# A change to a kernel

A Trainium2 kernel in raw Bass. Each change is traced through the code before it is run; then its result is given, and at the end why.

## The inputs

From the reference program:

~~~python
kernel_name = 'mk_gps_d2_gnn_r8_ede1a0'
~~~

The reference program's inputs, by name, type and shape:

~~~text
x: float32 [384, 1024]
src: int32 [12288]
dst: int32 [12288]
edge_type_5: int32 [12288]
L0_gnn_edge_type_weights: float32 [4]
L0_gnn_wq: float32 [1024, 1024]
L0_gnn_bq: float32 [1024]
L0_gnn_wk: float32 [1024, 1024]
L0_gnn_bk: float32 [1024]
L0_gnn_wv: float32 [1024, 1024]
L0_gnn_bv: float32 [1024]
L0_gnn_wiq: float32 [1024, 1024]
L0_gnn_biq: float32 [1024]
L0_gnn_wik: float32 [1024, 1024]
L0_gnn_bik: float32 [1024]
L0_gnn_wiv: float32 [1024, 1024]
L0_gnn_biv: float32 [1024]
L0_gnn_wo: float32 [1024, 1024]
L0_gnn_bo: float32 [1024]
L0_mix_beta: float32 [16]
L0_mix_Wq: float32 [1024, 1024]
L0_mix_bq: float32 [1024]
L0_mix_Wk: float32 [1024, 1024]
L0_mix_bk: float32 [1024]
L0_mix_Wv: float32 [1024, 1024]
L0_mix_bv: float32 [1024]
L0_mix_Wo: float32 [1024, 1024]
L0_mix_bo: float32 [1024]
L0_ffn_wqkv: float32 [24, 1024]
L0_ffn_w1: float32 [8, 704, 1024]
L0_ffn_w2: float32 [8, 1024, 352]
L1_gnn_W: float32 [1024, 1024]
L1_gnn_a: float32 [1, 2048]
L1_mix_W_Q: float32 [1024, 1024]
L1_mix_W_K: float32 [1024, 1024]
L1_mix_W_V: float32 [1024, 1024]
L1_mix_W_fc: float32 [1024, 1024]
L1_mix_gamma: float32 [1024]
L1_mix_beta: float32 [1024]
L1_ffn_centroids: float32 [8, 1024]
L1_ffn_w1: float32 [8, 1024, 512]
L1_ffn_b1: float32 [8, 512]
L1_ffn_w2: float32 [8, 512, 1024]
L1_ffn_b2: float32 [8, 1024]
L1_ffn_gamma: float32 [8, 1024]
L1_ffn_beta: float32 [8, 1024]
~~~

## The kernel

This version passes the check below. Parts that the changes do not touch are left out, as marked.

~~~python
from contextlib import ExitStack
import numpy as np
import concourse.bass as bass
from concourse import mybir
F32 = mybir.dt.float32
F16 = mybir.dt.float16
BF16 = mybir.dt.bfloat16
I32 = mybir.dt.int32
U32 = mybir.dt.uint32
ALU = mybir.AluOpType
ACT = mybir.ActivationFunctionType
AX = mybir.AxisListType
P = 128
N = 384
NB = N // P
D = 1024
KB = D // P
HEADS = 16
DH = D // HEADS
# ... lines 20 to 26 left out
NE = 8
F1 = 512
FB1 = F1 // P
SLOTS = 8
# ... lines 31 to 34 left out
CH_O = CH_B + 24
CH_L1 = CH_O + 16
# ... lines 37 to 40 left out
LAST = F0 - 2 * P
# ... lines 42 to 68 left out
PR_KV = 2 * NB
PR_NUM = PR_KV + 8
# ... lines 71 to 73 left out
class RouteSems:
    def __init__(self, sem, tag):
# ... lines 76 to 78 left out
        self.slots = sem(tag + "slots")
# ... lines 80 to 85 left out
class PassSems:
    def __init__(self, sem, tag, kind, over):
# ... lines 88 to 91 left out
        self.up_used = sem(tag + "up_used")
# ... lines 93 to 96 left out
        self.dn_used = sem(tag + "dn_used")
        self.y_done = sem(tag + "y_done")
# ... lines 99 to 113 left out
def program(nc, x, stream, c32, c16, cols_d, edges_d, erows_d, up0_d, dn0_d, wqkv_d, cent_d,
            bo_g, bo_m, a_lr, gam_d, bet_d, b2_d,
            xs, ys, yo, keys_d, w_lo, w_hi, n_lo, n_hi, out):
    with ExitStack() as ctx:
# ... lines 118 to 121 left out
        ring = sb("ring", [P, SLOTS, 1024])
# ... lines 123 to 125 left out
        Y = sb("Y", [P, 6, KB * N])
        G = sb("G", [P, 9216])
# ... lines 128 to 168 left out
        bank = [ctx.enter_context(nc.psum_tensor(f"bank{i}", [P, 512], F32)) for i in range(8)]
        ident = k32[:, 0:128]
        bdx = k32[:, 128:258]
        bd = k32[:, 128:256]
        later = k32[:, 258:386]
        ones = k32[:, 386:514]
# ... lines 175 to 178 left out
        hbase = k32[:, 691:715]
        iota = k16[:, 0:384]
        id16 = k16[:, 384:512]
        id384 = k16[:, 512:640]
        token = k16[:, 640:643]
# ... lines 184 to 190 stand in the diff
            return Y[:, s, :].rearrange("p (k n) -> p k n", k=KB)
        def YN(s):
            return Y[:, s, :].rearrange("p (b d) -> p b d", b=NB)
        landed = [sem(f"landed{r}") for r in range(SLOTS)]
        chunk_used = sem("chunk_used")
# ... lines 196 to 201 left out
        dn_last = sem("dn_last")
        xs_stored = sem("xs_stored")
        back_in = [sem(f"back_in{b}") for b in range(NB)]
        R0, R1 = RouteSems(sem, "r0_"), RouteSems(sem, "r1_")
        M0, M1s = PassSems(sem, "m0_", 0, False), PassSems(sem, "m1_", 1, False)
# ... lines 207 to 253 left out
        block_done = sem("block_done")
        x1_done = sem("x1_done")
        x2_done = sem("x2_done")
        hkv_done = sem("hkv_done")
        product_ready = sem("product_ready")
        product_taken = sem("product_taken")
# ... lines 260 to 264 left out
        spread_done = sem("spread_done")
# ... lines 266 to 270 left out
        tmp = [G[:, i * 3072:(i + 1) * 3072] for i in range(3)]
        W9 = NB * N
        absent, none = G[:, 0:W9 + 1], G[:, W9 + 1:2 * W9 + 2]
        late_w = G[:, 3072:3072 + W9]
        late_n = G[:, 4224:4224 + W9]
        S = G[:, 0:4 * NB * N].rearrange("p (u b n) -> p u b n", u=4, b=NB)
        PT = G[:, 4608:4608 + 4 * NB * N].rearrange("p (u b n) -> p u b n", u=4, b=NB)
        XgT = [Y[:, a, o:o + 1024].rearrange("p (k n) -> p k n", k=KB) for a, o in ((0, 0), (2, 1024))]
        Xg = Y[:, 0, 1024:2048]
        Yb = Y[:, 0, 2048:3072]
# ... lines 281 to 283 left out
        ringf = ring[:].rearrange("p r n -> p (r n)")
        late_T = Y[:, 1, 2432:2432 + 4 * P]
# ... lines 286 to 291 left out
        dnb_over = G[0:LAST, 8192:9216]
# ... lines 293 to 301 left out
        kvbd = G[:, 0:1024].rearrange("p (a c) -> p a c", a=8)
        ksbd = G[:, 7776:8800].rearrange("p (a c) -> p a c", a=8)
        V1 = G[:, 4608:4608 + NB * 1040].rearrange("p (b a c) -> p b a c", b=NB, a=8)
        CET = G[:, 1040:1040 + NB * N].rearrange("p (b n) -> p b n", b=NB)
        eT = G[:, 2304:2304 + NB * N].rearrange("p (b n) -> p b n", b=NB)
        dg = G[:, 3456:3456 + NB * P].rearrange("p (b n) -> p b n", b=NB)
        rden = Y[:, 3, 0:2 * N].rearrange("p (q n) -> p q n", q=2)
        rsm = G[:, 3860:3860 + NB]
        rsi = G[:, 3864:3864 + NB]
# ... lines 311 to 317 left out
        g8 = [G[:, r * 1024:(r + 1) * 1024] for r in range(9)]
        w1_even = thirds(Y[:, 4, :]) + [flat[0][:, 0:1024], flat[1][:, 0:1024], Y[:, 5, 1024:2048], g8[1], g8[2]]
        w2_even = g8[3:7] + [rows[:, 1, :], g8[0], g8[7], rows[:, 0, :]]
        w1_odd = [ring[:, r, :] for r in range(SLOTS)]
# ... lines 322 to 326 left out
        def _(sp):
            for b in range(NB):
                sp.dma_start(xr[:, b, :], x[b * P:(b + 1) * P, :]).then_inc(x_in[b], 16)
            def load(r, c):
                sp.dma_start(ring[:, r, :], stream[c]).then_inc(landed[r], 16)
            for r in range(2):
                load(r, r)
# ... lines 334 to 336 left out
            for r in range(2, SLOTS):
                load(r, r)
# ... lines 339 to 343 left out
            def next_chunk(g, r):
                sp.wait_ge(chunk_used, 8 * g - 7 + r)
                load(r, 8 * g + r)
            sp.wait_ge(keys_stored, 16)
            load_keys(1)
            for r in range(SLOTS):
                next_chunk(1, r)
            with sp.Fori(2, HG) as g:
                for r in range(SLOTS):
# ... lines 353 to 356 left out
            with sp.Fori(HG, CH_L1 // 8) as g:
                for r in range(SLOTS):
# ... lines 359 to 365 left out
            for j in range(4):
                sp.wait_ge(chunk_used, CH_L1 - 8 + ((j + 1) * UPW - 1) // 1024 + 1)
                load_up(0, j)
            sp.wait_ge(chunk_used, CH_L1)
            load_dn(0)
            sp.wait_ge(x1_done, 6)
            sp.dma_start(G[:, 6144:8192].rearrange("p (k n) -> p k n", k=2),
                         dn0_d[NE - 1, 0:2 * P, :].rearrange("(k p) n -> p k n", p=P)).then_inc(dn_last, 16)
            sp.dma_start(dnb_over, dn0_d[NE - 1, 2 * P:F0, :]).then_inc(dn_last, 16)
            def next_up(e):
                for j in range(4):
                    sp.wait_ge(M0.up_used, 4 * e - 3 + j)
                    load_up(e, j)
            next_up(1)
            with sp.Fori(2, NE) as e:
# ... lines 381 to 389 stand in the diff
                    next_chunk(g, r)
            def load_first_w1(r):
                sp.dma_start(w1_of[0][r], stream[CH_F1 + r]).then_inc(dn_in, 16)
            def load_w1(i, r):
                if i > 1:
                    sp.wait_ge(landed[r], 16 * (CH_F1 // 8 + i - 1))
                sp.dma_start(w1_of[i][r], stream[CH_F1 + 16 * i + r]).then_inc(landed[r], 16)
# ... lines 397 to 404 left out
            for r in range(SLOTS):
                next_chunk(CH_F1 // 8 - 1, r)
                if r == 3:
                    sp.wait_ge(product_taken, PR_NUM + 1)
                if r >= 3:
                    for n in range(2 * r - 6, 2 * r - 4):
                        if n < SLOTS:
                            load_first_w1(n)
                        else:
                            load_w2(0, n - SLOTS)
            for r in range(2, 5):
                load_w2(0, r)
            sp.wait_ge(product_taken, PR_NUM + 8)
# ... lines 418 to 420 left out
            for r in range(SLOTS):
# ... lines 422 to 427 left out
            for r in range(SLOTS):
                load_w2(1, r)
            for i in range(2, PAIRS):
                for j in range(4):
                    sp.wait_ge(M1s.up_used, 4 * i - 7 + j)
                    for r in (j, 4 + j):
                        load_w1(i, r)
            for i in range(1, PAIRS):
                if i < PAIRS - 1:
                    for j in range(4):
                        sp.wait_ge(M1s.dn_used, 4 * i - 3 + j)
# ... lines 439 to 442 left out
            for half in range(2):
                for b in range(NB):
                    sp.wait_ge(y_ready, 3 * half + b + 1)
                    o = slice(half * 512, (half + 1) * 512)
# ... lines 447 to 449 left out
        def _(pool):
            step = Chain(pool, gstep)
            def put(table, at, what, e, done, n, **how):
                if n:
                    pool.wait_ge(done, 16 * n)
                pool.indirect_dma_start(table, bass.IndirectOffsetOnAxis(ap=at[:, e:e + 1], axis=0),
                                        what[:, e:e + 1], None, **how).then_inc(done, 16)
# ... lines 457 to 519 left out
            def give_back(R, S, choices, turns, to):
                pool.wait_ge(R.dest_known, 1)
                if S is M0:
                    pool.wait_ge(S.y_stored, 16 * turns - 16)
                for b in range(NB):
                    if b == (S is M0):
                        pool.wait_ge(S.y_stored, 16 * turns)
                    for c in range(choices):
                        gather(to[:, c * NB + b, :], ys[0:(turns - (S is M0 and b == 0)) * CAP, :], 8 + c * NB + b, back_in[b])
            def overflow(R, S, kind, choices, rounds, last):
                for v in range(rounds * NE):
# ... lines 531 to 533 left out
                    if kind == 0:
                        for j in range(4):
                            pool.dma_start(G[:, j * UPW:(j + 1) * UPW], up0_d[e, j]).then_inc(S.weights, 16)
# ... lines 537 to 539 left out
                        pool.dma_start(dnb_over, dn0_d[e, 2 * P:F0, :]).then_inc(S.weights, 16)
                    else:
                        for r in range(SLOTS):
                            c = CH_F1 + 16 * (e // 2) + 8 * (r // 4) + 4 * (e % 2) + r % 4
                            pool.dma_start(G[:, r * 1024:(r + 1) * 1024], stream[c]).then_inc(S.weights, 16)
# ... lines 545 to 565 left out
            pool.wait_ge(M1s.up_used, 4 * (PAIRS - 1))
# ... lines 567 to 570 left out
        def _(act):
# ... lines 572 to 710 left out
            def act_hidden(S, v, kind, e):
                if kind == 0:
                    act.wait_ge(S.up_used, 4 * v + 4)
# ... lines 714 to 720 left out
            def output(S, v, kind, rows_out, free):
                if kind == 0:
                    act.wait_ge(S.dn_used, v + 1)
                    if free:
                        act.wait_ge(S.y_stored, 16 * v)
                    for half in range(2):
                        last = act.activation(Yb[:, half * 512:(half + 1) * 512], bank[5 + half][:], ACT.Copy)
                    last.then_inc(S.y_done, 1)
                act.wait_ge(S.y_done, v + 1)
                act.dma_start(rows_out[bass.ds(v * CAP, CAP), :], Yb).then_inc(S.y_stored, 16)
            def act_experts(S):
                def turn(e, q, free=True, last=False):
# ... lines 733 to 735 left out
                    output(S, e - 1, 0, ys, free)
# ... lines 737 to 740 left out
                rows_T(S, 2, 0, 2, 0)
                output(S, 0, 0, ys, False)
                with act.Fori(1, NE // 2 - 1) as i:
                    for q in range(2):
# ... lines 745 to 752 stand in the diff
                for k in range(4):
                    for a in range(2):
                        g = 8 * (2 * i + a) + k
                        last = act.activation(XgT[i % 2][:, k, a * HC:(a + 1) * HC],
# ... lines 757 to 769 left out
            def next_b2(i):
                act.wait_ge(M1s.y_done, i)
# ... lines 772 to 795 left out
            act_experts(M0)
# ... lines 797 to 801 left out
            for b in range(NB):
                for half in range(2):
                    if b < NB - 1:
                        act.wait_ge(block_done, D_W + 2 * b + half + 1)
                    else:
                        act.wait_ge(chunk_used, CH_L1 + 4 * half + 4)
# ... lines 808 to 811 left out
            evict_N(CH_L1 + 8, YN(2), ACT.Sigmoid, hkv_done)
            act.wait_ge(act_input, ZE)
            act.activation(eT[:], eT[:], ACT.Exp).then_inc(act_output, 1)
            for half in range(2):
                act.wait_ge(chunk_used, CH_L1 + 16 + 4 * half + 4)
# ... lines 817 to 822 left out
            for m in range(KB):
                act.wait_ge(chunk_used, CH_L1 + 24 + m + 1)
                act.activation(YT(1)[:, m, :], bank[m % 2][:, 0:N], ACT.Sigmoid).then_inc(t_evicted, 1)
# ... lines 826 to 847 left out
        def _(pe):
# ... lines 849 to 856 left out
            def keep_busy(n, to):
                for _ in range(n):
                    pe.matmul(bank[to][:, 0:N], id16, iota, start=True, stop=True)
            def logits(base, W, n, b):
                pe.wait_ge(t_evicted, base + 2 * b + 2)
                for k in range(KB):
                    last = pe.matmul(bank[2][:, b * n:(b + 1) * n], xtok(k, b), W[:, k, :],
# ... lines 864 to 866 left out
            def block_rows(b, slots, lhs, arrived, start, stop, half=1):
                for r in slots:
                    if b == 0:
                        pe.wait_ge(landed[r], arrived)
                    for k in range(2):
                        last = pe.matmul(bank[2 + 3 * half + b][:], lhs(2 * (r % 4) + k, b), ring[:, r, k * 512:(k + 1) * 512],
                                         start=(start and r == slots[0] and k == 0),
                                         stop=(stop and r == slots[-1] and k == 1), skip_group_check=True)
                    if b == NB - 1:
                        last.then_inc(chunk_used, 1)
                if b < NB - 1 and stop:
                    last.then_inc(block_done, 1)
            def chunk_T(r, rhs, free, arrived, to):
                pe.wait_ge(landed[r], arrived)
                pe.wait_ge(t_evicted, free)
                for k in range(KB):
                    last = pe.matmul(bank[to][:, 0:N], ring[:, r, k * P:(k + 1) * P], rhs(k),
                                     start=(k == 0), stop=(k == KB - 1))
                last.then_inc(chunk_used, 1)
            def chunk_N(r, lhs, k0, half, arrived, start, stop, before=None):
                pe.wait_ge(landed[r], arrived)
                for k in range(2):
                    for b in range(NB):
                        if before:
                            before(k, b)
                        last = pe.matmul(bank[2 + 3 * half + b][:], lhs(k0 + k, b),
                                         ring[:, r, k * 512:(k + 1) * 512],
                                         start=(start and k == 0), stop=(stop and k == 1), skip_group_check=True)
                last.then_inc(chunk_used, 1)
            def layer_N(g, lhs, arrived, wait_half):
# ... lines 897 to 901 left out
            def tok(area):
                v = YT(area)
                return lambda k, b: v[:, k, b * P:(b + 1) * P]
# ... lines 905 to 935 left out
            def head_sums(m):
# ... lines 937 to 940 left out
                pe.matmul(bank[2 + m % 2][:, 0:N], bd, YT(0)[:, m, :], start=True, stop=True).then_inc(mixs_ready, 1)
# ... lines 942 to 966 left out
            def apply(p):
# ... lines 968 to 971 left out
                for mb in range(NB):
                    pe.wait_ge(pt_taken, 6 * p + 3 + mb + 1)
                    for a in range(2):
                        h = 2 * p + a
                        last = pe.matmul(bank[7][a * DH:(a + 1) * DH, 0:N], YN(3)[:, mb, h * DH:(h + 1) * DH],
                                         PT[:, 2 * (p % 2) + a, mb, :], start=(mb == 0), stop=(mb == NB - 1),
                                         skip_group_check=True)
# ... lines 979 to 981 left out
            for kk in range(4):
                chunk_N(kk, tok(5), 2 * kk, 0, 16 * (CH_B // 8 + 3), kk == 0, kk == 3)
            pe.wait_ge(t_evicted, T_O)
            scores(0)
            for kk in range(4):
                chunk_N(4 + kk, tok(5), 2 * kk, 1, 16 * (CH_B // 8 + 3), kk == 0, kk == 3)
# ... lines 988 to 1003 left out
            for kk in range(4):
                chunk_N(kk, tok(2), 2 * kk, 0, 16 * (CH_O // 8 + 1), kk == 0, False)
            pe.wait_ge(av_taken, HP)
            for kk in range(4):
                chunk_N(4 + kk, tok(4), 2 * kk, 0, 16 * (CH_O // 8 + 1), False, kk == 3)
# ... lines 1009 to 1015 left out
            def raw_logits(b, half):
                pe.wait_ge(t_evicted, T_LN2 + 2 * b + half + 1)
                to = bank[2][:, b * 24:(b + 1) * 24] if b < NB - 1 else bank[5][:, 0:24]
                for k in range(4 * half, 4 * half + 4):
                    last = pe.matmul(to, xtok(k, b), wqkv[:, k, :], start=(k == 0), stop=(k == KB - 1))
# ... lines 1021 to 1023 left out
            arrived = 16 * (CH_O // 8 + 2)
            pe.wait_ge(biases_and_gates_in, 64)
            block_rows(0, range(0, 4), tok(2), arrived, True, False)
            block_rows(0, gnn_slots, tok(4), arrived, False, True)
            for b in range(1, NB):
                block_rows(b, range(0, 2), tok(2), arrived, True, False)
                for half in range(2):
                    turn_raw(half, b - 1)
                if b == 1:
                    pe.matmul(bank[5][:, 24:48], ones, small_sums, start=True, stop=True).then_inc(pe_output, 1)
                block_rows(b, range(2, 4), tok(2), arrived, False, False)
                for half in range(2):
                    raw_logits(b - 1, half)
                block_rows(b, gnn_slots, tok(4), arrived, False, True)
# ... lines 1038 to 1052 left out
            def list_rows(first, last):
                for e in range(first, last):
                    pe.wait_ge(R0.slots, e + 1)
# ... lines 1056 to 1059 left out
            def select_first_rows(half):
# ... lines 1061 to 1065 left out
                last.then_inc(M0.xt_ready, 1)
# ... lines 1067 to 1075 left out
            def up(S, v, kind, W, arrived, buf=0):
                for j in range(4):
                    if j % 2 == 0:
                        pe.wait_ge(S.xt_done, 2 * v + j // 2 + 1)
                    arrived(j)
                    for k in range(2):
                        x_ = XgT[buf][:, 2 * j + k, :]
                        se = dict(start=(j == 0 and k == 0), stop=(j == 3 and k == 1))
                        if kind == 0:
                            for h in range(2):
                                o = j * UPW + (2 * k + h) * F0
                                last = pe.matmul(bank[2 + h][:, 0:F0], x_, W[:, o:o + F0], **se)
                        else:
                            o = j * 1024 + k * 512
                            last = pe.matmul(bank[2][:], x_, W[:, o:o + 512], **se)
                    last.then_inc(S.up_used, 1)
            def turn_hidden(S, v, kind):
                pe.wait_ge(S.h_ready, v + 1)
                for f in range(3 if kind == 0 else 4):
# ... lines 1095 to 1101 stand in the diff
                arrived(0)
                if kind == 0:
                    for half in range(2):
                        for f in range(3):
                            h_ = hT[0:LAST, f, :] if f == 2 else hT[:, f, :]
# ... lines 1107 to 1113 stand in the diff
            pe.wait_ge(xn_ready, 2 * NB)
            select_first_rows(0)
            list_rows(1, 4)
            select_first_rows(1)
            list_rows(4, NE)
# ... lines 1119 to 1122 left out
            def pe_experts(S, R, up_, down_):
# ... lines 1124 to 1140 left out
                turn_hidden(S, 1, kind)
                with pe.Fori(1, NE // 2 - 1) as i:
                    for q in range(2):
                        turn(2 * i + q, q)
                turn(NE - 2, 0)
# ... lines 1146 to 1155 stand in the diff
            def pe_overflow(R, S, kind, layer, rounds):
                pe.wait_ge(R.flagged, 1)
                over = pe.value_load(flag[0:1, layer:layer + 1])
                with pe.If(over > 0):
                    for r in range(rounds):
# ... lines 1161 to 1168 left out
                    with pe.Fori(0, rounds) as r:
                        with pe.Fori(0, NE) as e:
# ... lines 1171 to 1173 left out
                            up(S, v, kind, G, lambda j: None)
                            turn_hidden(S, v, kind)
                            if kind == 0:
                                down(S, v, kind, G, dnb_over, lambda j: None, False)
                            else:
                                down1(S, v, G)
            def down1(S, v, W):
                pe.wait_ge(S.ht_done, v + 1)
                for kk in range(2):
                    for half in range(2):
                        r = 4 + 2 * kk + half
                        for k in range(2):
                            last = pe.matmul(bank[5 + half][:], hT[:, 2 * kk + k, :],
                                             W[:, r * 1024 + k * 512:r * 1024 + (k + 1) * 512],
                                             start=(kk == 0 and k == 0), stop=(kk == 1 and k == 1),
                                             skip_group_check=True)
                        last.then_inc(S.dn_used, 1)
            for b in range(NB):
# ... lines 1192 to 1203 stand in the diff
            turn_block(T_LN3, 2 * NB, 0)
            for b in range(NB):
                pe.wait_ge(t_evicted, T_LN3 + 2 * b + 2)
                for half in range(2):
                    block_rows(b, range(4 * half, 4 * half + 4), xtok, arr(0)(half), True, True, half)
                    if b == 0:
                        turn_block(T_LN3, 2 * NB, half + 1)
            layer_N(0, xtok, arr(1), lambda half: pe.wait_ge(hkv_done, 2 * NB - 1 + half))
            pe.wait_ge(pe_input, DIAG)
            for b in range(NB):
                last = pe.matmul(bank[0][:, b * P:(b + 1) * P], ones, dg[:, b, :], start=True, stop=True)
            last.then_inc(pe_output, 1)
            layer_N(0, xtok, arr(2), lambda half: pe.wait_ge(hkv_done, N_K + 3 * half + 3))
            pe.wait_ge(pe_input, CETS)
            for b in range(NB):
                for db in range(NB):
                    pe.matmul(bank[1][:, b:b + 1], CET[:, db, b * P:(b + 1) * P], ones[:, 0:1],
# ... lines 1221 to 1230 left out
            for a in range(8):
                if a == 0:
                    pe.wait_ge(product_taken, 1)
                if a >= 2:
                    pe.wait_ge(product_taken, PR_KV + a - 1)
                for b in range(NB):
                    last = pe.matmul(bank[a % 2][:, 0:130], K[:, b, a * P:(a + 1) * P], V1[:, b, a, :],
                                     start=(b == 0), stop=(b == NB - 1))
                last.then_inc(product_ready, 1)
            def attend(a):
                pe.wait_ge(t_evicted, T_Q + a + 1)
                if a < 2:
# ... lines 1243 to 1250 stand in the diff
                    pe.wait_ge(product_taken, PR_NUM)
                chunk_T(m, lambda k: xnT[:, k, :], T_Q + m - 1, arr(3)(m), m % 2)
# ... lines 1253 to 1275 stand in the diff
                for k in range(4):
                    last = pe.transpose(bank[half][:, k * P:(k + 1) * P],
                                        xr[:, b, (4 * half + k) * P:(4 * half + k + 1) * P], ident)
                last.then_inc(tp_ready, 1)
            def affinities(b, half):
                pe.wait_ge(t_evicted, T_FE + 2 * b + half + 1)
                to = bank[2][:, b * NE:(b + 1) * NE] if b < NB - 1 else bank[5][:, 0:NE]
                for k in range(4 * half, 4 * half + 4):
                    last = pe.matmul(to, xtok(k, b), cent[:, k, :], start=(k == 0), stop=(k == KB - 1))
# ... lines 1285 to 1287 left out
            pe.matmul(bank[5][:, NE:2 * NE], ones, cent_sums, start=True, stop=True).then_inc(pe_output, 1)
            for half in range(2):
                turn_features(half, 0)
            fc_block(2, 0)
            for half in range(2):
                affinities(0, half)
            fc_block(2, 1)
# ... lines 1295 to 1315 left out
            pe.wait_ge(R1.slots, 1)
            pe.wait_ge(xh_ready, NB)
            select_first_pair(0)
            pe.wait_ge(R1.slots, 2)
# ... lines 1320 to 1344 left out
            def up_pair(i):
                if i:
                    pe.wait_ge(M1s.h_ready, i)
                for j in range(4):
# ... lines 1349 to 1354 left out
                    if i:
                        for r in (j, 4 + j):
                            pe.wait_ge(landed[r], 16 * (CH_F1 // 8 + i))
                    elif j == 0:
                        pe.wait_ge(dn_in, 32 * (NE - 1) + 16 * SLOTS)
                    for k in range(2):
                        for a in range(2):
                            last = pe.matmul(bank[2][a * HC:(a + 1) * HC, :],
                                             XgT[i % 2][:, 2 * j + k, a * HC:(a + 1) * HC], w1_of[i][4 * a + j][:, k * 512:(k + 1) * 512],
                                             start=(j == 0 and k == 0), stop=(j == 3 and k == 1),
                                             skip_group_check=True)
                    last.then_inc(M1s.up_used, 1)
            def down_pair(i):
                pe.wait_ge(M1s.ht_done, i + 1)
                if i:
                    pe.wait_ge(M1s.y_done, i)
                else:
                    pe.wait_ge(upper_done, 3)
                for kk in range(2):
                    for half in range(2):
                        j = 2 * kk + half
                        pe.wait_ge(quarter_in[j], 16 * NE + 32 * i + 32)
                        for k in range(2):
                            for a in range(2):
                                last = pe.matmul(bank[5 + half][a * HC:(a + 1) * HC, :],
# ... lines 1380 to 1382 left out
                                                 skip_group_check=True)
                        last.then_inc(M1s.dn_used, 1)
# ... lines 1385 to 1393 left out
            def spread(n, half, b, Yp):
                o = half * 512
                last = pe.matmul(sums[3 * half + b][:], spread_T[n][:, b * P:(b + 1) * P], Yp[:, o:o + 512],
                                 start=(n == 0), stop=(n == DIRECT - 1), skip_group_check=True)
                if n == DIRECT - 1:
                    last.then_inc(spread_done, 1)
            pe.wait_ge(M1s.y_done, PAIRS - 1)
            for m in range(6):
                if m == 5:
                    pe.wait_ge(M1s.ht_done, PAIRS)
                spread(0, m // 3, m % 3, Yb)
            down_pair(PAIRS - 1)
            for half in range(2):
                pe.wait_ge(M1s.y_done, PAIRS + half)
# ... lines 1408 to 1411 left out
        def _(v):
            step = Chain(v, dstep)
            tt, ts, stt = v.tensor_tensor, v.tensor_scalar, v.scalar_tensor_tensor
# ... lines 1415 to 1418 left out
            def rstd_of(n, b=0, z=NB):
                ts(ve[:, b:z], mv[:, b:z, 1], EPS, None, ALU.add).then_inc(var_ready, 1)
# ... lines 1421 to 1448 left out
            def dedup(layer, q):
# ... lines 1450 to 1468 left out
                ts(ridx[:, g8], spot[:, 1, :], beyond, None, ALU.add).then_inc(spots_ready, 1)
# ... lines 1470 to 1477 left out
            ts(spw[:, 3, :], spw[:, 2, :], 1.0, None, ALU.add).then_inc(act_input, 1)
# ... lines 1479 to 1501 left out
            with v.Fori(0, 2) as s:
# ... lines 1503 to 1508 left out
                ts(tmp[0], tmp[1], 1.0, None, ALU.add).then_inc(sp_in, 1)
# ... lines 1510 to 1521 left out
            for m in range(KB):
                v.wait_ge(mixs_ready, m + 1)
                s_ = bank[2 + m % 2][:, 0:N]
                r_ = tmp[0][:, m * N:(m + 1) * N]
                step(v.reciprocal(r_, s_))
                step(tt(YT(2)[:, m, :], YT(2)[:, m, :], s_, ALU.mult))
                tt(YT(2)[:, m, :], YT(2)[:, m, :], r_, ALU.mult).then_inc(mixs_taken, 1)
# ... lines 1529 to 1534 left out
            for b in range(NB):
                own = mask[:, b, b * P:(b + 1) * P]
# ... lines 1537 to 1554 left out
            def weigh(g):
# ... lines 1556 to 1559 left out
                for u in (q, q + 1):
                    ts(S[:, u, b, :], S[:, u, b, :], rinv[:, u, b:b + 1], None, ALU.mult).then_inc(normed, 1)
# ... lines 1562 to 1611 left out
            def route_logits(a, z, arrived):
                v.wait_ge(pe_output, arrived)
# ... lines 1614 to 1649 left out
            for b in range(NB):
                if b < NB - 1:
                    v.wait_ge(block_done, b + 1)
# ... lines 1653 to 1680 left out
            def route(R, cap):
                v.wait_ge(R.ranked, 1)
                step(stt(posm, bank[2][:, 96:120], 1.0, small(168, 24), ALU.add, ALU.mult))
                tt(first_rows, iota[:, 1:CAP + 1].unsqueeze(1).to_broadcast([P, NB, CAP]),
                   b3(posm)[:, :, 0:1].to_broadcast([P, NB, CAP]), ALU.is_equal).then_inc(R.slots, 1)
                v.tensor_copy(rank, bank[2][:, 96:120])
                v.tensor_reduce(cmax, bank[2][:, 120:128], AX.X, ALU.max)
                for e in range(1, NE):
                    one_hot_slots(e, posm).then_inc(R.slots, 1)
# ... lines 1690 to 1716 left out
            def v_hidden(S, v_, kind, chain):
# ... lines 1718 to 1724 left out
                else:
                    v.wait_ge(S.up_used, 4 * v_ + 4)
                    v.tensor_copy(hid, bank[2][:]).then_inc(S.h_ready, 1)
            def v_output(S, v_, arrived, free):
                v.wait_ge(S.dn_used, 4 * v_ + 4)
                arrived(v_)
                if free:
                    v.wait_ge(S.y_stored, 16 * v_)
                for half in range(2):
                    o = slice(half * 512, (half + 1) * 512)
                    last = tt(Yb[:, o], bank[5 + half][:], b2row[:, o], ALU.add)
                last.then_inc(S.y_done, 1)
            def v_experts():
                v_hidden(M0, 0, 0, step)
                v.wait_ge(turned_ready, 1)
                v.tensor_copy(late_T, bank[7][:])
                with v.Fori(1, NE) as e:
                    step.enter(e - 1, 1)
                    v_hidden(M0, e, 0, step)
                    step.leave(NE - 1)
            def v_rows_T(i):
                v.wait_ge(M1s.xt_ready, 2 * i + 2)
                for k in range(4):
                    for a in range(2):
                        g = 8 * (2 * i + a) + 4 + k
                        last = ts(XgT[i % 2][:, 4 + k, a * HC:(a + 1) * HC],
# ... lines 1751 to 1753 left out
            def v_pairs():
# ... lines 1755 to 1763 left out
                for b in range(NB):
                    v.wait_ge(back_in[b], 48)
                    step(stt(xr[:, b, :], back1[:, b, :], sc[:, b:b + 1], xr[:, b, :], ALU.mult, ALU.add))
                b2_arrived(PAIRS - 1)
                for half in range(2):
                    v.wait_ge(M1s.dn_used, 4 * PAIRS - 1 + half)
                    o = slice(half * 512, (half + 1) * 512)
                    tt(Xg[:, o], bank[5 + half][:], b2row[:, o], ALU.add).then_inc(M1s.y_done, 1)
            def keep_sums(kind, put):
                for m in range(6):
                    last = put((last_sums, sums)[kind][m][:], kept_sums[kind][:, m, :])
                return last
            def v_overflow(R, S, kind, layer, choices, cap, rounds, over_col):
# ... lines 1777 to 1779 left out
                with v.If(over > 0):
                    v.wait_ge(spread_done, 6 * kind + 6)
                    chain(keep_sums(kind, lambda bank_, kept_: v.tensor_copy(kept_, bank_)))
                    for r in range(rounds):
                        if r:
                            v.wait_ge(R.over_listed, r)
                        chain(ts(posr, posm, -float(cap + CAP * r), None, ALU.add))
# ... lines 1787 to 1792 left out
                    for r in range(1, rounds):
                        chain(ts(posr, rank, float(cap + CAP * r), float((NE - 1) * CAP), ALU.is_ge, ALU.mult))
                        chain(tt(rowid, rowid, posr, ALU.add))
                    chain(ts(inr, rank, float(cap), None, ALU.is_ge))
# ... lines 1797 to 1832 left out
            step(ts(m1, dlt, 1.0, None, ALU.add))
# ... lines 1834 to 1836 left out
            for e in (NE - 1, NE - 2):
# ... lines 1838 to 1840 left out
                for b in range(NB if e == NE - 1 else 1):
                    m = b if e == NE - 1 else NB
                    last = ts(gated[:, m * P:(m + 1) * P], iota[:, 1:CAP + 1], posm[:, b * 8 + e:b * 8 + e + 1],
# ... lines 1844 to 1848 left out
            for b in range(NB):
                v.wait_ge(back_in[b], 32)
                for c in range(2):
                    ins = stt(xr[:, b, :], back[:, c * NB + b, :], sc[:, c * NB + b:c * NB + b + 1], xr[:, b, :],
                              ALU.mult, ALU.add)
                    step(ins)
                for half in range(2):
# ... lines 1856 to 1862 stand in the diff
                aggregate(b)
                rstd_of(4 + b, b, b + 1)
                normalise_block(xn, xr, b, xn_ready)
            v.wait_ge(l1_rows_in, 48)
            h = YN(0)
# ... lines 1868 to 1873 left out
            for b in range(NB):
                last = ts(dg[:, b, :], ident, al[:, b:b + 1], None, ALU.mult)
            last.then_inc(pe_input, 1)
            v.wait_ge(pe_output, ALBC)
            for b in range(NB):
                last = ts(CET[:, b, :], bank[0][:, 0:N], ar[:, b:b + 1], -1.0, ALU.add, ALU.mult)
# ... lines 1880 to 1888 left out
            step(ts(rsm, bank[1][:, 0:NB], 1e-5, None, ALU.add))
            step(v.reciprocal(rsi, rsm))
            t_ = YN(4)
            for half in range(2):
                for b in range(NB):
                    v.wait_ge(product_ready, 3 * half + b + 1)
                    ts(t_[:, b, half * 512:(half + 1) * 512], bank[2 + 3 * half + b][:], rsi[:, b:b + 1], None,
                       ALU.mult).then_inc(product_taken, 1)
            v.wait_ge(product_taken, PR_KV)
            ts(Y[:, 5, :], Y[:, 4, :], 0.0, None, ALU.min).then_inc(act_input, 1)
# ... lines 1899 to 1905 stand in the diff
            step(stt(xf, Y[:, 5, :], -1.0, xf, ALU.add, ALU.add))
            step(v.tensor_reduce(cent_sums, cent[:].rearrange("p k n -> p n k"), AX.X, ALU.add))
            step(ts(cent_sums, cent_sums, -1.0, None, ALU.mult))
            for a in range(8):
                v.wait_ge(product_ready, PR_NUM + a + 1)
# ... lines 1911 to 1917 stand in the diff
            aff3 = aff.rearrange("p (b e) -> p b e", b=NB)
            def normalise_features(b):
                ts(xn[:, b, :], xr[:, b, :], mv[:, b, 0:1], root[:, b:b + 1], ALU.subtract, ALU.mult).then_inc(xn_ready, 1)
            def first_choice():
                v.wait_ge(pe_output, AFF2)
# ... lines 1923 to 1929 left out
            def route_pairs():
                v.wait_ge(R1.ranked, 1)
                step(stt(posm, bank[2][:, 96:120], 1.0, small(168, 24), ALU.add, ALU.mult))
                tt(first_pair.rearrange("p b (e n) -> p b e n", e=2),
                   iota[:, 1:HC + 1].unsqueeze(1).unsqueeze(1).to_broadcast([P, NB, 2, HC]),
                   b3(posm)[:, :, 0:2].unsqueeze(3).to_broadcast([P, NB, 2, HC]), ALU.is_equal).then_inc(R1.slots, 1)
                half_slots(2, NE).then_inc(R1.slots, 1)
                v.tensor_copy(rank, bank[2][:, 96:120])
                step(v.tensor_reduce(cmax, bank[2][:, 120:128], AX.X, ALU.max))
                step(ts(cmax, cmax, float(HC), None, ALU.is_gt))
# ... lines 1940 to 1943 left out
            for b in range(NB):
                for half in range(2):
                    if b < NB - 1:
                        v.wait_ge(block_done, D_FC + 2 * b + half + 1)
                    else:
                        v.wait_ge(chunk_used, CH_L1 + 36 + 4 * half)
                    o = slice(half * 512, (half + 1) * 512)
# ... lines 1951 to 1954 left out
                ts(ve[:, b:b + 1], mv[:, b:b + 1, 1], EPS, None, ALU.add).then_inc(var_ready, 1)
                step(stt(z3[:, b, :], z3[:, b, :], mv[:, b, 0:1], rows[:, 0, :], ALU.subtract, ALU.mult))
                rstd_from(7 + 3 * b, b, b + 1)
                for half in range(2):
                    o = slice(half * 512, (half + 1) * 512)
# ... lines 1960 to 1967 left out
                ts(ve[:, b:b + 1], ve[:, b:b + 1], EPS, None, ALU.add).then_inc(var_ready, 1)
# ... lines 1969 to 1973 left out
                ts(xh[:, b, :], xr[:, b, :], mv[:, b, 0:1], both[:, b:b + 1], ALU.subtract, ALU.mult).then_inc(xh_ready, 1)
# ... lines 1975 to 1994 left out
            for half in range(2):
                for b in range(NB):
                    v.wait_ge(spread_done, 6 + 3 * half + b + 1)
# ... lines 1998 to 2023 left out
def constants():
# ... lines 2025 to 2027 left out
    bd = (part // DH == col // DH).astype(f)
    headcol = (part // DH == np.arange(2)[None, :]).astype(f)
# ... lines 2030 to 2034 left out
    c32 = np.concatenate([ident, bd, headcol, later, np.ones((P, P), f), iota8, ebase, beyond, same, ebase / 2], 1)
    token = np.arange(N).reshape(NB, P).T
    c16 = np.concatenate([np.tile(np.arange(N), (P, 1)), ident, ident * N, token, np.zeros((P, 1)), later,
                          np.ones((P, P))], 1).astype(np.float16)
    return c32, c16
def kernel(**inputs):
    import concourse.bacc as bacc
    from concourse.bass_utils import run_bass_kernel_spmd as run
    I = {k: np.asarray(a) for k, a in inputs.items()}
# ... lines 2044 to 2046 left out
    cols = np.concatenate(
        [col(I[n]) for n in ("L0_mix_bq", "L0_mix_bk", "L0_mix_bv", "L0_gnn_bq", "L0_gnn_bk", "L0_gnn_bv",
                             "L0_gnn_biq", "L0_gnn_bik", "L0_gnn_biv")]
        + [col(np.repeat(I["L0_mix_beta"], DH)), col(I["L1_ffn_b1"], 32), col(I["L1_ffn_gamma"], 64),
# ... lines 2051 to 2069 left out
        args.append(nc.dram_tensor(name, (n, D), F32, kind="Internal").ap())
# ... lines 2071 to 2077 left out
~~~

## The check

Each version is built for the chip and then run in the instruction-level simulator with its race detector on. The run must end, and the outputs must be finite and agree with the reference within bounds. A version can fail by a data race, a semaphore race, a deadlock, NaN or inf, wrong values, a read of memory that it has not written, or a refusal by the build. The simulator fills memory that was never written with NaN and refuses most reads of bytes that still belong to an earlier tile.

## Change 1, to the kernel above

~~~diff
--- before.py
+++ after.py
@@ -184,7 +184,7 @@
         later16 = k16[:, 644:772]
         ones16 = k16[:, 772:900]
         sums = [bank[i] for i in (0, 1, 2, 3, 7, 4)]
-        last_sums = [bank[i] for i in range(2, 8)]
+        last_sums = [bank[i] for i in (2, 3, 4, 7, 6, 5)]
         def pair_banks(i):
             return ((0, 1), (3, 7))[i % 2]
         def YT(s):
@@ -381,9 +381,11 @@
                 next_up(e)
                 sp.wait_ge(M0.dn_used, e - 1)
                 load_dn(e - 1)
+            sp.wait_ge(M0.up_used, 4 * NE)
+            for r in range(6):
+                load(r, CH_L1 + r)
             sp.wait_ge(M0.dn_used, NE - 1)
-            sp.wait_ge(back_in[1], 32)
-            for r in range(SLOTS):
+            for r in range(6, SLOTS):
                 load(r, CH_L1 + r)
             with sp.Fori(CH_L1 // 8 + 1, CH_F1 // 8 - 1) as g:
                 for r in range(SLOTS):
@@ -745,8 +747,8 @@
                         turn(2 * i + q, q)
                 turn(NE - 2, 0)
                 turn(NE - 1, 1, last=True)
-                act.wait_ge(S.dn_used, NE)
                 for half in range(2):
+                    act.wait_ge(S.dn_used, NE + half)
                     act.activation(Xg[:, half * 512:(half + 1) * 512], bank[5 + half][:], ACT.Copy).then_inc(S.y_done, 1)
             def pair_rows_T(i):
                 act.wait_ge(M1s.xt_ready, 2 * i + 1)
@@ -1095,7 +1097,7 @@
                     n = LAST if kind == 0 and f == 2 else P
                     last = pe.transpose(bank[4][0:n, f * P:(f + 1) * P], hid[:, f * P:f * P + n], ident)
                 last.then_inc(S.ht_ready, 1)
-            def down(S, v, kind, W, Wb, arrived, free):
+            def down(S, v, kind, W, Wb, arrived, free, by_half=False):
                 pe.wait_ge(S.ht_done, v + 1)
                 if free:
                     pe.wait_ge(S.y_done, v)
@@ -1107,7 +1109,8 @@
                             w_ = (Wb[:, half * 512:(half + 1) * 512] if f == 2 else
                                   W[:, 6144 + f * 1024 + half * 512:6144 + f * 1024 + (half + 1) * 512])
                             last = pe.matmul(bank[5 + half][:], h_, w_, start=(f == 0), stop=(f == 2))
-                    last.then_inc(S.dn_used, 1)
+                        if half or by_half:
+                            last.then_inc(S.dn_used, 1)
             rank_rows(R0)
             keep_busy(3, 6)
             pe.wait_ge(R0.slots, 1)
@@ -1146,10 +1149,14 @@
                 up_(NE - 1, 1)
                 down_(NE - 2)
                 turn_hidden(S, NE - 1, kind)
+                pe.wait_ge(M0.y_done, NE - 1)
+                for half in range(2):
+                    pe.matmul(last_sums[3 * half][:], late_T[:, 3 * P:4 * P], Yb[:, half * 512:(half + 1) * 512],
+                              start=True, stop=False, skip_group_check=True)
                 down_(NE - 1)
             def down0(e):
                 if isinstance(e, int) and e == NE - 1:
-                    down(M0, e, 0, G, dnb_over, lambda j: pe.wait_ge(dn_last, 32), True)
+                    down(M0, e, 0, G, dnb_over, lambda j: pe.wait_ge(dn_last, 32), True, True)
                 else:
                     down(M0, e, 0, ringf, dnb, dn_arrived0(e), not isinstance(e, int) or e > 0)
             pe_experts(M0, R0, lambda e, b: up(M0, e, 0, ringf, up_arrived0(e), b), down0)
@@ -1192,12 +1199,9 @@
                 for half in range(2):
                     o = slice(half * 512, (half + 1) * 512)
                     if b == 0:
-                        if half:
-                            pe.wait_ge(M0.y_done, NE)
-                        pe.matmul(last_sums[3 * half][:], late_T[:, 3 * P:4 * P], Yb[:, o], start=True, stop=False)
                         pe.wait_ge(M0.y_done, NE + half)
                     pe.matmul(last_sums[3 * half + b][:], late_T[:, b * P:(b + 1) * P], Xg[:, o], start=(b > 0),
-                              stop=True).then_inc(spread_done, 1)
+                              stop=True, skip_group_check=True).then_inc(spread_done, 1)
             pe_overflow(R0, O0, 0, 0, ROUNDS)
             def arr(g):
                 return lambda r: 16 * (CH_L1 // 8 + g + 1)
@@ -1243,8 +1247,11 @@
                     pe.wait_ge(product_taken, PR_KV)
                 else:
                     pe.wait_ge(product_taken, PR_NUM + a - 1)
-                for to, what in ((5 + 2 * (a % 2), ksbd), (4 + 2 * (a % 2), kvbd)):
-                    last = pe.matmul(bank[to][:, 0:N], what[:, a, :], YT(1)[:, a, :], start=True, stop=True)
+                lower, upper = slice(0, DH), slice(DH, P)
+                for to, what, own, other in ((4 + 2 * (a % 2), kvbd, lower, lower), (4 + 2 * (a % 2), kvbd, upper, upper),
+                                             (5 + 2 * (a % 2), ksbd, lower, upper), (5 + 2 * (a % 2), ksbd, upper, lower)):
+                    last = pe.matmul(bank[to][other, 0:N], what[own, a, other], YT(1)[own, a, :], start=True, stop=True,
+                                     skip_group_check=True)
                 last.then_inc(product_ready, 1)
             for m in range(KB):
                 if m == 0:
@@ -1253,23 +1260,24 @@
                 if m:
                     attend(m - 1)
             attend(7)
-            def attended(k):
-                return tok(2)(k, 0)
-            def fc_first_block(half):
-                for r in range(4 * half, 4 * half + 4):
-                    pe.wait_ge(landed[r], arr(4)(r))
-                    if half == 0:
-                        pe.wait_ge(product_taken, PR_NUM + 2 * r + 2)
+            def fc_rows(b, slots):
+                for r in slots:
+                    if b == 0:
+                        pe.wait_ge(landed[r], arr(4)(r))
+                        if r < 4:
+                            pe.wait_ge(product_taken, PR_NUM + 2 * r + 2)
                     for k in range(2):
-                        last = pe.matmul(bank[2 + 3 * half][:], attended(2 * (r % 4) + k), ring[:, r, k * 512:(k + 1) * 512],
-                                         start=(r % 4 == 0 and k == 0), stop=(r % 4 == 3 and k == 1))
-                last.then_inc(block_done, 1)
+                        last = pe.matmul(bank[2 + r // 4 * 3 + b][:], tok(2)(2 * (r % 4) + k, b), ring[:, r, k * 512:(k + 1) * 512],
+                                         start=(r % 4 == 0 and k == 0), stop=(r % 4 == 3 and k == 1),
+                                         skip_group_check=True)
+                    if r % 4 == 3:
+                        last.then_inc(block_done, 1)
             def fc_block(b, half):
                 block_rows(b, range(4 * half, 4 * half + 4), tok(2), 0, True, True, half)
-            for half in range(2):
-                fc_first_block(half)
-            for half in range(2):
-                fc_block(1, half)
+            fc_rows(0, range(0, 3))
+            fc_rows(1, range(0, 2))
+            fc_rows(0, range(3, 8))
+            fc_rows(1, range(2, 8))
             def turn_features(half, b):
                 pe.wait_ge(x2_done, 2 * NB + 2 * b + half + 1)
                 pe.wait_ge(t_evicted, T_FE + 2 * b + half - 1)
@@ -1856,7 +1864,6 @@
                     v.wait_ge(spread_done, 2 * b + half + 1)
                     d = xr[:, b, half * 512:(half + 1) * 512]
                     tt(d, d, last_sums[3 * half + b][:], ALU.add).then_inc(x2_done, 1)
-                for half in range(2):
                     v.wait_ge(x2_done, 2 * b + half + 1)
                     last = half_stats(xr, b, half)
                 step(last)
@@ -1899,7 +1906,7 @@
             for a in range(8):
                 v.wait_ge(product_ready, PR_KV + a + 1)
                 tt(kvbd[:, a, :], bank[a % 2][:, 0:P], bd, ALU.mult)
-                ts(ksbd[:, a, :], bd, bank[a % 2][:, P:P + 1], None, ALU.mult).then_inc(product_taken, 1)
+                ts(ksbd[:, a, :], ones, bank[a % 2][:, P:P + 1], None, ALU.mult).then_inc(product_taken, 1)
             v.wait_ge(act_output, EL)
             xf = xr[:].rearrange("p b d -> p (b d)")
             step(stt(xf, Y[:, 4, :], 0.0, xf, ALU.max, ALU.add))
@@ -1911,7 +1918,9 @@
                 r_ = rden[:, a % 2, :]
                 step(ts(r_, bank[5 + 2 * (a % 2)][:, 0:N], 1e-8, None, ALU.add))
                 step(v.reciprocal(r_, r_))
-                tt(YT(2)[:, a, :], bank[4 + 2 * (a % 2)][:, 0:N], r_, ALU.mult).then_inc(product_taken, 1)
+                for own, other in ((slice(0, DH), slice(DH, P)), (slice(DH, P), slice(0, DH))):
+                    last = tt(YT(2)[own, a, :], bank[4 + 2 * (a % 2)][own, 0:N], r_[other], ALU.mult)
+                last.then_inc(product_taken, 1)
             z3, xh = YN(3), YN(3)
             root, both = al, ar
             aff = small(216, 24)
~~~

### Trace

1. Hunks in the diff's order.
 - `last_sums` becomes banks (2, 3, 4, 7, 6, 5), so index `3*half+b` maps half 0 to 2, 3, 4 and half 1 to 7, 6, 5.
 - SP loads ring slots 0 to 5 after `up_used` 4*NE and slots 6, 7 after `dn_used` NE-1. The `back_in[1]` wait is removed.
 - ACT waits `dn_used` at NE+half before each half of Xg.
 - `down` gains `by_half`, which adds an increment after half 0.
 - `pe_experts` issues the two `late_T[3P:4P]` matmuls before the last `down_`; `down0` passes `by_half=True` for the last expert.
 - The spread loop drops those matmuls and one `y_done` wait.
 - `attend` uses four 64x64 products into banks 4 to 7.
 - `fc_rows` replaces `fc_first_block` and part of `fc_block`.
 - The LN3 loop on VectorE merges its two half loops.
 - `ksbd` is made from `ones` instead of `bd`, and the final multiply swaps partition halves of `r_`.

2. `dn_used` counts. Experts 0 to 6 each increment once, at half 1, giving 7. The last expert gives 8 after half 0 and 9 after half 1. ACT waits 8 and 9, so it reads bank 5 while PE writes bank 6. `output` waits v+1 for v up to 6, and SP waits at most 7. The counts agree. `O0` keeps `by_half=False`, one increment per turn.

3. Ring loads. The up weights span `j*UPW` within columns 0 to 6143, since down weights begin at `6144 + f*1024`; that is slots 0 to 5. `up_used` 32 means every up product, expert 7 included, has read them. Slots 6 and 7 are read by downs 0 to 6 only, since the last down uses G and `dnb_over`; `dn_used` 7 closes that. Was `back_in[1]` guarding ring bytes? The gather writes `to`, and VectorE reads `back` after `back_in`, later than that wait fired, so the wait could not have protected a `back` inside the ring. The definition of `back` is left out.

4. Early late matmuls. `turn_hidden(S, 7)` waits `h_ready` 8, which comes after banks 2 and 3 were consumed; the body of the kind 0 hidden stage is left out. `late_T` is copied from bank 7 by VectorE before its loop over e = 1..7, ahead of the eighth hidden. `Yb` holds expert 6 at `y_done` 7, which PE now waits for, and no later M0 turn rewrites `Yb`. Targets are bank 2 and bank 7. Down 7 writes only banks 5 and 6 with `start=(f == 0)`, and the PSUM page says a first matmul clears only its own bank, so the open groups in 2 and 7 survive.

5. Spread loop. b=0: wait `y_done` 8, accumulate in bank 2; wait 9, accumulate in bank 7. b=1: banks 3 and 6; b=2: banks 4 and 5. ACT has read 5 and 6 by `y_done` 9, and bank 4's transposes were consumed by `ht_done`. `spread_done` runs 1 to 6 in the order `2*b+half+1`, matching VectorE.

6. Who reuses those banks next? `pe_overflow` is conditional; then comes `turn_block(T_LN3, 2 * NB, 0)` and `block_rows`, whose target is `bank[2 + 3 * half + b]`: half 1 goes to 5, 6, 7 for b = 0, 1, 2. The old `last_sums` had the same map, so block b's products overwrote only banks that block b's residual add had read before `xn` b was normalised. The new map puts block 2's half 1 in bank 5 and block 0's in bank 7.

7. Running it by hand on PE: `turn_block` 0; wait `t_evicted` T_LN3+2 (block 0 evicted); `block_rows` b=0 half 0 into bank 2, read already; `turn_block` 1; then `block_rows` b=0 half 1, slots 4 to 7, into bank 5 with `start=True`. Its waits are `landed[r]` only. `turn_block` 2 comes afterwards.

8. On VectorE: block 0 does `tt(d, d, last_sums[3 * half + b][:], ...)` from banks 2 and 7, normalises, increments `xn_ready`. Block 1 reads 3 and 6 and normalises. Block 2 waits `back_in[2]`, does its two weighted adds, then reads bank 4 and bank 5. Is that bank 5 read before PE's write in step 7? What PE has heard from VectorE is at most block 1's `xn_ready`, through `turn_block` 1. The body of `turn_block` is left out, but its third argument is the block and a turn of block 1 needs `xn` block 1; the printed call for block 2 stands after the bank 5 write. The `landed` waits follow the SP queue, where the chunks are loaded as soon as the experts finish, earlier than before, without the `back_in[1]` wait. No printed line makes PE wait for block 2's read: `x2_done` 2*NB is not waited for here.

9. Consequence: PE writes bank 5 while, or before, VectorE reads block 2's second half of it. The PSUM page states that two engines on one bank and quadrant at once collide, and an early write replaces the sum outright. The b=2 half 1 write to bank 7 is harmless, and bank 6 matches at b=1. So bank 5 is the single exposed bank.

10. `attend`. For own = lower, `ksbd[lower, a, upper]` lands head 0's denominator on partitions 64 to 127, and VectorE multiplies numerator `own` by `r_[other]`, so heads match. Unmasked `ksbd` is needed here and present from `ones`. The multiply has one PSUM input and one SBUF input, so the quadrant hazard for two SBUF inputs does not apply. The two products in one bank are on different quadrants, which the PSUM page keeps apart both for the bits and for collisions.

11. `fc_rows`. Block 0 slots 0 to 2 into bank 2, then block 1 slots 0, 1 into bank 3, whose slots and features were already waited for. Slot 3 waits PR_NUM+8, so every attend bank is read before bank 5 is written at r=4. `block_done` increments come in the order b0h0, b0h1, b1h0, b1h1, as consumed. The interleaved groups lie in different banks.

12. Merged half loop: each `half_stats` follows its own `x2_done` wait on the same engine; this completes in order and only tightens VectorE's sequence.

13. Weighing: counts, ring reuse, the half-head products and the feature layer all close. The permuted `last_sums` leaves the bank 5 overwrite by layer 1's block 0 unordered with the residual read of block 2. The race detector should meet that first; wrong values would be the symptom behind it. The remaining doubt is the hidden body of `turn_block`.

Verdict before the run: it fails with a data race (chance of passing: 9 in 100).

### Result

The version failed with a data race.

~~~text
PsumBankConflict: PSUM bank conflict (core 0): DVE READ(bank5) and the earlier PE WRITE(bank5) both use PSUM bank 5, partitions 0-31, and nothing orders them: the earlier instruction is PE instruction #1393 and engine DVE is only synchronized with PE instructions through #1369.
Prior Instruction I-4948 :  PE Matmult out=[dt.float32@bank5_set:[[512, 128], [1, 512]]] in=[dt.float32@ring_set+7680:[[8192, 128], [1, 512]], dt.float32@xnT_set+2688:[[3072, 128], [1, 128]]] start_tensor_calc=False stop_tensor_calc=True tile_size=(128, 128) tile_position=(0, 0)  update:S[block_done]++1
Current Instruction I-7381 : DVE TensorTensor wait:S[spread_done]>=6 out=[dt.float32@xr_set+2560:[[3072, 128], [1, 512]]] in=[dt.float32@xr_set+2560:[[3072, 128], [1, 512]], dt.float32@bank5_set:[[512, 128], [1, 512]]] op=AluOpType.add  update:S[x2_done]++1
~~~

## Trying a fix

Step 8 found it. PE #1393, the last matmul of block 0's half 1, writes bank 5, while DVE, synchronized only through #1369, still reads block 2's residual half there. PE must wait for `x2_done` 2*NB before that write.

~~~diff
--- before.py
+++ after.py
@@ -1210,4 +1210,6 @@
                 pe.wait_ge(t_evicted, T_LN3 + 2 * b + 2)
                 for half in range(2):
+                    if b == 0 and half:
+                        pe.wait_ge(x2_done, 2 * NB)
                     block_rows(b, range(4 * half, 4 * half + 4), xtok, arr(0)(half), True, True, half)
                     if b == 0:
~~~

VectorE's sixth `x2_done` increment sits on the bank 5 read, so the wait orders the overwrite behind it. All six spread products are issued earlier on PE, so no cycle arises from them. Banks 3, 4, 6 and 7 stay covered by the eviction waits. No count changes. The remaining risk is a fault hidden behind this one, in the earlier ring loads, the 64-row products of `attend` or `fc_rows`; their printed counts close. Chance of passing: 82 in 100.

The patched version passed the check.

The run confirms that the single wait orders VectorE's bank 5 read before PE's overwrite, and that nothing hidden behind it fails the check; the patched version was not run on a chip. It cures the fault. It gives up overlap: block 0's second-half product now waits for block 2's residual adds. Placing the block 2 turn before that product would likely do too, but that rests on the left-out `turn_block` body. No run tested the other hunks alone.

## Why change 1 failed

A sum held in a bank may be overwritten with `start=True` only after the last read of that sum. The rule follows from the PSUM page: such a product replaces the sum, and two engines on one bank and quadrant at the same time collide. A chip could go wrong either way, because nothing in the failing version prevents it. Before the change, banks 2 to 7 in order matched `bank[2 + 3 * half + b]`, so each block's sums shared banks with that same block's products.

The trace in hindsight. The forecast was right. Steps 6 to 8 decided it: the bank map, the bank 5 product issued before the turn of block 2, and VectorE's later read of bank 5. Step 8 rested on the left-out body of `turn_block`, taking its third argument as the block; the detector, which finds no order between that product and block 2's read, bears its conclusion out. Step 9's claim that bank 5 alone is exposed fits the runs: the message names that bank, and one wait for it is enough to pass. Steps 3 and 4 relied on left-out definitions and stages; the patched version keeps those lines, the early product into bank 7 included, and passes the check as a whole. Step 10 goes too far on collisions: the PSUM page lets two engines work on different quadrants of one bank, but for two TensorE writes it quotes a guide by which different row tiles may not access one bank at the same time, and the two products of each `attend` bank lie on different row tiles. The passing run does not settle that point for a chip. Step 13's wrong values were not seen, since the detector stopped the run.

To carry over. When accumulator banks are permuted, list for each bank the next product that writes it, and check that this product is ordered after the last read of the block now held there. A list that matched the later bank formula may have been the ordering itself.
